# A change to a kernel

A Trainium2 kernel in raw Bass. Each change is traced through the code before it is run; then its result is given, and at the end why.

## The inputs

The reference program's inputs, by name, type and shape:

~~~text
x: float32 [8, 128, 256]
ctx_2048: float32 [8, 128, 256]
L0_xattn_ssm_kernel: float32 [16, 256]
L0_xattn_D: float32 [16]
L0_ffn_wq_gate: int32 [704, 256]
L0_ffn_s_gate: float32 [704]
L0_ffn_wq_up: int32 [704, 256]
L0_ffn_s_up: float32 [704]
L0_ffn_wq_down: int32 [256, 704]
L0_ffn_s_down: float32 [256]
~~~

## The kernel

This version passes the check below.

~~~python
from contextlib import ExitStack
import concourse.bass as bass
from concourse import mybir
F32 = mybir.dt.float32
F32R = mybir.dt.float32r
F16 = mybir.dt.float16
I32 = mybir.dt.int32
ALU = mybir.AluOpType
ACT = mybir.ActivationFunctionType
P = 128
B, H, C, L = 8, 16, 8, 256
HID = 704
ZERO_POINT = 128.0
EPS = 1e-5
HALVES = L // P
EXT = C + C // 2
GROUP = C * B
COLS = 4 * GROUP + GROUP // 2
MADE = 5 * GROUP
TILE_HEADS = P // (B * C)
TILES = H // TILE_HEADS
BLOCK_TILES = 2
BLOCK_HEADS = BLOCK_TILES * TILE_HEADS
BLOCKS = H // BLOCK_HEADS
LAST = BLOCKS - 1
ROWS = BLOCK_TILES * P
CHUNKS = -(-HID // P)
FULL = CHUNKS - 1
TAIL = HID - FULL * P
assert 2 * TAIL == P
BUFFER = [0, 1, 2, 0, 1, 2, 0, 1, 2, 0, 1, 0, 1, 0, 1, 0]
DIRECT = 4
DVE_MADE = 2
HIGH_ON_DVE = []
LOW_ON_DVE = [(LAST, 1), (LAST, 4)]
UNMERGED = 2
TWICE_MERGED = 3
EARLY_TURNS = 6
VECTOR_STATS = 2
CHANNEL = B * TILE_HEADS
SPARE = 3 * CHANNEL
BACK = 4 * P + SPARE
CROSS = BACK + 3 * (P + SPARE)
TERMS = CROSS + P
TERM_SLOTS = [0, P, 2 * P, 3 * P, BACK, BACK + P + SPARE, BACK + 2 * (P + SPARE), CROSS]
ONCE_SLOTS = [0, 2 * P, BACK, BACK + 2 * (P + SPARE)]
TWICE_SLOTS = [0, BACK]
def view(ap, offset, dims):
    return bass.AP(ap.tensor, ap.offset + offset, [list(ap.ap[0])] + [list(d) for d in dims])
def gate_lanes(t):
    return slice(0, P if t < FULL else TAIL)
def up_lanes(t):
    return slice(0, P) if t < FULL else slice(TAIL, P)
def build(nc, x, ctx_skip, taps, wg_t, s_gate, wu_t, s_up, wd_t, s_down, taps_pad, out):
    with ExitStack() as ctx:
        def sb(name, shape, dt=F32):
            return ctx.enter_context(nc.sbuf_tensor(name, shape, dt))
        def sem(name):
            return ctx.enter_context(nc.semaphore(name))
        x_sb = sb("x_sb", [P, TILES, L])
        k_skip = sb("k_skip", [P, H + H * HALVES * EXT * B])
        skip_all = k_skip[:, 0:H]
        k_ext = k_skip[:, H:].rearrange("p (h c n) -> p h c n", h=H, c=HALVES)
        products = sb("products", [P, H, HALVES * MADE])
        toeplitz = sb("toeplitz", [P, H, L])
        taps_sb = sb("taps_sb", [H, P + L])
        anti = sb("anti", [P, P])
        ident = sb("ident", [P, P])
        zeros = sb("zeros", [P, 2 * P], F16)
        minus_half = sb("minus_half", [P, 2])
        q_rows = sb("q_rows", [P, 2, L])
        q_ext = sb("q_ext", [P, 2, TILE_HEADS * HALVES * EXT * B])
        terms = sb("terms", [P, 2, HALVES * TERMS])
        f_rows = sb("f_rows", [P, 2, L])
        f_parts = sb("f_parts", [P, 2, 2, HALVES, ROWS], F16)
        stats_q = sb("stats_q", [P, TILES, 6])
        moments_q = sb("moments_q", [P, TILES, 2])
        variance_q = sb("variance_q", [P, TILES])
        minus_mean_q = sb("minus_mean_q", [P, TILES])
        spread_q = sb("spread_q", [P, TILES])
        scratch = sb("scratch", [P, 2, TILES, L])
        rstd_q = sb("rstd_q", [P, TILES])
        shift_q = sb("shift_q", [P, TILES])
        stats_f = sb("stats_f", [P, TILES, 6])
        moments_f = sb("moments_f", [P, TILES, 2])
        variance_f = sb("variance_f", [P, TILES])
        rstd_f = sb("rstd_f", [P, TILES])
        shift_f = sb("shift_f", [P, TILES])
        wg_int = sb("wg_int", [P, HALVES, HID], I32)
        wu_int = sb("wu_int", [P, HALVES, HID], I32)
        wd_int = sb("wd_int", [P, CHUNKS, L], I32)
        wgu = sb("wgu", [P, HALVES, 2 * HID], F16)
        wd = sb("wd", [P, CHUNKS, L], F32R)
        sg_sb = sb("sg_sb", [P, CHUNKS])
        su_sb = sb("su_sb", [P, CHUNKS])
        sd_sb = sb("sd_sb", [P, L])
        gate_act = sb("gate_act", [P, 2, CHUNKS, ROWS])
        hidden = sb("hidden", [P, 2, CHUNKS, ROWS])
        h_hi = sb("h_hi", [P, 2, FULL, ROWS], F32R)
        h_lo = sb("h_lo", [P, 2, FULL, ROWS], F32R)
        h_tail = sb("h_tail", [P, 2, ROWS], F32R)
        ffn_out = sb("ffn_out", [P, 2, 2, L])
        BANK = 512
        HALF0 = BANK - COLS
        conv = [ctx.enter_context(nc.psum_tensor(f"conv{n}", [P, 2 * BANK], F32)) for n in range(3)]
        turn = ctx.enter_context(nc.psum_tensor("turn", [P, BANK], F32))
        turned = turn[:, 0:L]
        down = ctx.enter_context(nc.psum_tensor("down", [P, 2, L], F32))
        zeros_ready = sem("zeros_ready")
        ident_zeroed = sem("ident_zeroed")
        half_ready = sem("half_ready")
        ident_ready = sem("ident_ready")
        anti_ready = sem("anti_ready")
        taps_loaded = sem("taps_loaded")
        taps_ready = sem("taps_ready")
        taps_stored = sem("taps_stored")
        direct_loaded = [sem("direct0_loaded"), sem("direct1_loaded"), sem("direct2_loaded")]
        direct_ready = sem("direct_ready")
        toeplitz_loaded = [sem("toeplitz4_loaded"), sem("toeplitz6_loaded"), sem("toeplitz8_loaded"), sem("toeplitz12_loaded")]
        x_loaded = [sem("x0_loaded"), sem("x1_loaded"), sem("x23_loaded"), sem("x4_loaded")]
        k_loaded = [sem("k0_loaded"), sem("k1_loaded"), sem("k2_loaded"), sem("k4_loaded"), sem("k8_loaded"), sem("k12_loaded")]
        wg_loaded, wu_loaded, wd_loaded = sem("wg_loaded"), sem("wu_loaded"), sem("wd_loaded")
        scales_loaded = sem("scales_loaded")
        w_ready, wd_ready = sem("w_ready"), sem("wd_ready")
        first_made = sem("first_made")
        squares_made = sem("squares_made")
        pairs_made = sem("pairs_made")
        conv_done = sem("conv_done")
        q_stats = sem("q_stats")
        q_moments = sem("q_moments")
        q_variance = sem("q_variance")
        q_rstd = sem("q_rstd")
        q_shift = sem("q_shift")
        q_centered = sem("q_centered")
        q_spread = sem("q_spread")
        q_pair_variance = sem("q_pair_variance")
        q_pair_rstd = sem("q_pair_rstd")
        q_normed = sem("q_normed")
        q_turned = sem("q_turned")
        q_ready = sem("q_ready")
        terms_ready = sem("terms_ready")
        wrapped = sem("wrapped")
        merged = sem("merged")
        back_merged = sem("back_merged")
        all_merged = sem("all_merged")
        summed = sem("summed")
        x1_ready = sem("x1_ready")
        f_stats = sem("f_stats")
        f_moments = sem("f_moments")
        f_variance = sem("f_variance")
        f_rstd = sem("f_rstd")
        f_shift = sem("f_shift")
        f_normed = sem("f_normed")
        f_turned = sem("f_turned")
        f_high = sem("f_high")
        f_ready = sem("f_ready")
        gate_up_done = sem("gate_up_done")
        gate_act_ready = sem("gate_act_ready")
        hidden_ready = sem("hidden_ready")
        h_hi_ready = sem("h_hi_ready")
        dve_high_ready = sem("dve_high_ready")
        pool_low_ready = sem("pool_low_ready")
        dve_low_ready = sem("dve_low_ready")
        tail_ready = sem("tail_ready")
        block_down = sem("block_down")
        last_down = sem("last_down")
        out_scaled = sem("out_scaled")
        pool_out_ready = sem("pool_out_ready")
        dve_out_ready = sem("dve_out_ready")
        out_stored = sem("out_stored")
        def wait(eng, semaphore, count):
            if count > 0:
                eng.wait_ge(semaphore, count)
        def chunk(i, t):
            return CHUNKS * i + t
        def low_on_dve(i, t):
            return (i, t) in LOW_ON_DVE
        def low_count(i, t):
            mine = low_on_dve(i, t)
            return sum(low_on_dve(j, u) == mine for j in range(i + 1) for u in range(FULL)
                       if (j, u) <= (i, t))
        def low_ready(i, t):
            return dve_low_ready if low_on_dve(i, t) else pool_low_ready
        def high_of(i, t):
            return h_hi[:, i % 2, t, :] if t < FULL else h_tail[TAIL:P, i % 2, :]
        def low_of(i, t):
            return h_lo[:, i % 2, t, :] if t < FULL else h_tail[0:TAIL, i % 2, :]
        def bank_of(i, t):
            n, half = divmod(t, 2) if i == LAST and t < 4 else (2, t % 2)
            return conv[n][:, half * BANK:(half + 1) * BANK].rearrange("p (n l) -> p n l", n=2)
        def down_of(i, r):
            return turned if i == LAST and r == 1 else down[:, r, :]
        def scaled_of(i, r):
            return down_of(i, r) if add_on_dve(i, r) else ffn_out[:, i % 2, r, :]
        def turned_q(t):
            return down[:, 0, :] if t < EARLY_TURNS else turned
        def heads_until(buffer, n):
            return max([h + 1 for h in range(n) if BUFFER[h] == buffer], default=0)
        def gate_of(i, t):
            return bank_of(i, t)[gate_lanes(t), 0, :]
        def up_of(i, t):
            return bank_of(i, t)[up_lanes(t), 1 if t < FULL else 0, :]
        def rows_of(t):
            return slice((t % BLOCK_TILES) * P, (t % BLOCK_TILES + 1) * P)
        def parts_of(t, part):
            return f_parts[:, (t // BLOCK_TILES) % 2, part, :, rows_of(t)]
        def high_on_dve(i, t):
            return (i, t) in HIGH_ON_DVE
        def high_count(i, t):
            mine = high_on_dve(i, t)
            return sum(high_on_dve(j, u) == mine for j in range(i + 1) for u in range(CHUNKS) if (j, u) <= (i, t))
        def subtract_high(eng, i, t, done):
            wait(eng, dve_high_ready if high_on_dve(i, t) else h_hi_ready, high_count(i, t))
            eng.tensor_tensor(low_of(i, t), hidden[up_lanes(t), i % 2, t, :], high_of(i, t),
                              ALU.subtract).then_inc(done, 1)
        def add_on_dve(i, r):
            return i == LAST and r == 1
        def add_count(i, r):
            mine = add_on_dve(i, r)
            return sum(add_on_dve(j, u) == mine for j in range(i + 1) for u in range(2) if (j, u) <= (i, r))
        def merge_front(eng, t):
            z = terms[:, t % 2, :]
            even = view(z, 0, [[TERMS, HALVES], [2 * P, 2], [1, P]])
            odd = view(z, P, [[TERMS, HALVES], [2 * P, 2], [1, P]])
            wait(eng, terms_ready, TILE_HEADS * (t + 1))
            eng.tensor_tensor(even, even, odd, ALU.add).then_inc(merged, 1)
        def merge_back(eng, t):
            z = terms[:, t % 2, :]
            even = view(z, BACK, [[TERMS, HALVES], [2 * (P + SPARE), 2], [1, P]])
            odd = view(z, BACK + P + SPARE, [[TERMS, HALVES], [2 * (P + SPARE), 2], [1, P]])
            wait(eng, terms_ready, TILE_HEADS * (t + 1))
            wait(eng, wrapped, t + 1)
            eng.tensor_tensor(even, even, odd, ALU.add).then_inc(back_merged, 1)
        def merge_last(eng, t):
            z = terms[:, t % 2, :]
            first = view(z, 0, [[TERMS, HALVES], [BACK, 2], [1, P]])
            second = view(z, 2 * P, [[TERMS, HALVES], [BACK + 2 * SPARE, 2], [1, P]])
            wait(eng, merged, t + 1 - UNMERGED)
            wait(eng, back_merged, t + 1 - UNMERGED)
            eng.tensor_tensor(first, first, second, ALU.add).then_inc(all_merged, 1)
        def add_ffn(eng, i, r, done):
            x1 = x_sb[:, i * BLOCK_TILES + r, :]
            wait(eng, out_scaled, 2 * i + r + 1)
            eng.tensor_tensor(x1, x1, scaled_of(i, r), ALU.add).then_inc(done, 1)
        block = ctx.enter_context(nc.Block())
        @block.sync
        def _(sp):
            def load_direct(first, last, done):
                src = bass.AP(taps.tensor, first * (P + L) + 1, [[1, P], [P + L, last - first], [1, L]])
                sp.dma_start(toeplitz[:, first:last, :], src).then_inc(done, 16)
            def load_toeplitz(first, last, done):
                src = bass.AP(taps_pad.tensor, first * (P + L) + 1, [[1, P], [P + L, last - first], [1, L]])
                sp.dma_start(toeplitz[:, first:last, :], src).then_inc(done, 16)
            def load_k(first, last, done):
                row = HALVES * EXT * B
                columns = slice(H + first * row if first else 0, H + last * row)
                sp.dma_start(k_skip[:, columns], ctx_skip[:, columns]).then_inc(done, 16)
            def load_x(first, last, done):
                sp.dma_start(x_sb[:, first:last, :],
                             x[first * P:last * P, :].rearrange("(t p) l -> p t l", p=P)).then_inc(done, 16)
            def store(i, r):
                wait(sp, dve_out_ready if add_on_dve(i, r) else pool_out_ready, add_count(i, r))
                n = i * BLOCK_TILES + r
                sp.dma_start(out[n * P:(n + 1) * P, :], x_sb[:, n, :]).then_inc(out_stored, 16)
            load_k(0, 1, k_loaded[0])
            load_direct(0, 1, direct_loaded[0])
            load_k(1, 2, k_loaded[1])
            load_direct(1, 2, direct_loaded[1])
            load_x(1, 2, x_loaded[1])
            load_k(2, 4, k_loaded[2])
            load_direct(2, 4, direct_loaded[2])
            load_x(2, 4, x_loaded[2])
            load_k(4, 8, k_loaded[3])
            sp.wait_ge(direct_loaded[2], 16)
            sp.wait_ge(taps_stored, 16)
            load_toeplitz(4, 6, toeplitz_loaded[0])
            load_toeplitz(6, 8, toeplitz_loaded[1])
            load_k(8, 12, k_loaded[4])
            load_x(4, TILES, x_loaded[3])
            load_toeplitz(8, 12, toeplitz_loaded[2])
            sp.dma_start(wg_int[:, :, :], wg_t.rearrange("(c p) n -> p c n", p=P)).then_inc(wg_loaded, 16)
            sp.dma_start(wu_int[:, :, :], wu_t.rearrange("(c p) n -> p c n", p=P)).then_inc(wu_loaded, 16)
            sp.dma_start(sg_sb[:, :], s_gate).then_inc(scales_loaded, 16)
            sp.dma_start(su_sb[:, :], s_up).then_inc(scales_loaded, 16)
            sp.dma_start(sd_sb[:, :], s_down.partition_broadcast(P)).then_inc(scales_loaded, 16)
            load_k(12, H, k_loaded[5])
            load_toeplitz(12, H, toeplitz_loaded[3])
            sp.dma_start(wd_int[:, 0:FULL, :],
                         wd_t[0:FULL * P, :].rearrange("(t p) n -> p t n", p=P)).then_inc(wd_loaded, 16)
            for lanes in (gate_lanes(FULL), up_lanes(FULL)):
                sp.dma_start(wd_int[lanes, FULL, :], wd_t[FULL * P:HID, :]).then_inc(wd_loaded, 16)
            for i in range(BLOCKS):
                store(i, 0)
                store(i, 1)
            sp.wait_ge(out_stored, 16 * TILES)
        @block.gpsimd
        def _(pool):
            def root_q(t):
                wait(pool, q_variance, t + 1)
                nc.gpsimd.tensor_tensor(rstd_q[:, t:t + 1], variance_q[:, t:t + 1], minus_half[:, 0:1],
                                        ALU.pow).then_inc(q_rstd, 1)
            def root_q_pair(t):
                wait(pool, q_pair_variance, (t - VECTOR_STATS) // 2 + 1)
                nc.gpsimd.tensor_tensor(rstd_q[:, t:t + 2], variance_q[:, t:t + 2], minus_half[:, :],
                                        ALU.pow).then_inc(q_pair_rstd, 1)
            def root_f(t):
                wait(pool, f_variance, t + 1)
                nc.gpsimd.tensor_tensor(rstd_f[:, t:t + 1], variance_f[:, t:t + 1], minus_half[:, 0:1],
                                        ALU.pow).then_inc(f_rstd, 1)
            def add_skip_to_taps():
                nc.gpsimd.tensor_tensor(taps_sb[:, P:P + 1], taps_sb[:, P:P + 1], taps_sb[:, 0:1],
                                        ALU.add).then_inc(taps_ready, 1)
            def pairs(n, first, last):
                k = k_ext[:, n, first:last, :]
                halves = last - first
                nc.gpsimd.tensor_tensor(
                    view(products[:, n:n + 1], first * MADE + GROUP, [[MADE, halves], [GROUP, 4], [1, GROUP]]),
                    view(k, 0, [[EXT * B, halves], [0, 4], [1, GROUP]]),
                    view(k, B, [[EXT * B, halves], [B, 4], [1, GROUP]]), ALU.mult).then_inc(pairs_made, halves)
            def low(i, t):
                subtract_high(nc.gpsimd, i, t, pool_low_ready)
            def add(i, r):
                add_ffn(nc.gpsimd, i, r, pool_out_ready)
            nc.gpsimd.memset(anti[:, :], 0.0).then_inc(ident_zeroed, 1)
            nc.gpsimd.memset(ident[:, :], 0.0).then_inc(ident_zeroed, 1)
            nc.gpsimd.memset(minus_half[:, :], -0.5).then_inc(half_ready, 1)
            pool.wait_ge(ident_zeroed, 2)
            nc.gpsimd.affine_select(out=anti[:, :], in_=anti[:, :], compare_op=ALU.not_equal, fill=1.0,
                                    base=1 - P, pattern=[[1, P]], channel_multiplier=1).then_inc(anti_ready, 1)
            nc.gpsimd.affine_select(out=ident[:, :], in_=ident[:, :], compare_op=ALU.not_equal, fill=1.0,
                                    base=0, pattern=[[-1, P]], channel_multiplier=1).then_inc(ident_ready, 1)
            pool.wait_ge(half_ready, 1)
            root_q(0)
            pool.wait_ge(taps_loaded, 16)
            add_skip_to_taps()
            pool.wait_ge(k_loaded[2], 16)
            pairs(2, 0, 1)
            pairs(2, 1, 2)
            root_q(1)
            pairs(3, 0, 1)
            pairs(3, 1, 2)
            root_q_pair(2)
            pool.wait_ge(k_loaded[3], 16)
            pairs(4, 0, 2)
            pairs(5, 0, 2)
            pairs(6, 0, 2)
            pairs(7, 0, 2)
            pool.wait_ge(k_loaded[4], 16)
            pairs(8, 0, 2)
            root_q_pair(4)
            merge_front(nc.gpsimd, 2)
            root_f(0)
            pairs(9, 0, 2)
            root_f(1)
            pairs(10, 0, 2)
            root_q_pair(6)
            pairs(11, 0, 2)
            merge_front(nc.gpsimd, 3)
            pool.wait_ge(k_loaded[5], 16)
            pairs(12, 0, 2)
            root_f(2)
            merge_front(nc.gpsimd, 4)
            low(0, 0)
            low(0, 1)
            low(0, 2)
            root_f(3)
            pairs(13, 0, 2)
            pairs(14, 0, 2)
            pairs(15, 0, 2)
            merge_front(nc.gpsimd, 5)
            root_f(4)
            low(0, 3)
            low(0, 4)
            merge_front(nc.gpsimd, 6)
            root_f(5)
            low(1, 0)
            low(1, 1)
            low(1, 2)
            add(0, 0)
            low(1, 3)
            merge_front(nc.gpsimd, 7)
            root_f(6)
            low(1, 4)
            root_f(7)
            low(2, 0)
            low(2, 1)
            add(0, 1)
            low(2, 2)
            add(1, 0)
            add(1, 1)
            low(2, 3)
            low(2, 4)
            low(3, 0)
            low(3, 2)
            low(3, 3)
            add(2, 0)
            add(2, 1)
            add(3, 0)
        @block.scalar
        def _(act):
            def squares(n):
                nc.scalar.activation(
                    view(products[:, n:n + 1], 0, [[MADE, HALVES], [1, GROUP]]),
                    view(k_ext[:, n:n + 1], 0, [[EXT * B, HALVES], [1, GROUP]]), ACT.Square).then_inc(squares_made, 1)
            def center_q(t):
                act.wait_ge(x_loaded[t // 2 + 1 if t < 4 else 3], 16)
                nc.scalar.activation(scratch[:, 0, t, :], x_sb[:, t, :], ACT.Copy, scale=-1.0 / L,
                                     accum_out=minus_mean_q[:, t:t + 1]).then_inc(q_centered, 1)
            def spread_of_q(t):
                wait(act, q_centered, t + 1 - VECTOR_STATS)
                nc.scalar.activation(scratch[:, 1, t, :], x_sb[:, t, :], ACT.Square, bias=minus_mean_q[:, t:t + 1],
                                     accum_out=spread_q[:, t:t + 1]).then_inc(q_spread, 1)
            def norm_q(t):
                wait(act, q_shift, t + 1)
                nc.scalar.activation(q_rows[:, t % 2, :], x_sb[:, t, :], ACT.Identity, bias=shift_q[:, t:t + 1],
                                     scale=rstd_q[:, t:t + 1]).then_inc(q_normed, 1)
            def norm_f(t):
                wait(act, f_shift, t + 1)
                nc.scalar.activation(f_rows[:, t % 2, :], x_sb[:, t, :], ACT.Identity, bias=shift_f[:, t:t + 1],
                                     scale=rstd_f[:, t:t + 1]).then_inc(f_normed, 1)
            def evict_q(t):
                wait(act, q_turned, t + 1)
                wait(act, terms_ready, TILE_HEADS * (t - 1))
                o, src = q_ext[:, t % 2, :], turned_q(t)
                half, head = EXT * B, HALVES * EXT * B
                nc.scalar.activation(
                    view(o, 0, [[head, TILE_HEADS], [half, HALVES], [1, C * B]]),
                    view(src, 0, [[1, TILE_HEADS], [P, HALVES], [TILE_HEADS, C * B]]), ACT.Copy)
                nc.scalar.activation(
                    view(o, C * B, [[head, TILE_HEADS], [half, HALVES], [1, 4 * B]]),
                    view(src, 0, [[1, TILE_HEADS], [P, HALVES], [TILE_HEADS, 4 * B]]),
                    ACT.Copy).then_inc(q_ready, 1)
            def wrap(t):
                z = terms[:, t % 2, :]
                slots = [[TERMS, HALVES], [P + SPARE + CHANNEL, 3], [1, 3 * CHANNEL]]
                wait(act, terms_ready, TILE_HEADS * (t + 1))
                nc.scalar.activation(view(z, BACK - 2 * CHANNEL, slots), view(z, BACK - 2 * CHANNEL + P, slots),
                                     ACT.Copy).then_inc(wrapped, 1)
            def high_f(t):
                wait(act, f_turned, t + 1)
                nc.scalar.activation(parts_of(t, 0), turned.rearrange("p (c l) -> p c l", c=HALVES), ACT.Copy).then_inc(f_high, 1)
            def gate(i, t):
                wait(act, gate_up_done, chunk(i, t) + 1)
                nc.scalar.activation(gate_act[up_lanes(t), i % 2, t, :], gate_of(i, t), ACT.Silu,
                                     scale=sg_sb[gate_lanes(t), t:t + 1]).then_inc(gate_act_ready, 1)
            def hidden_high(i, t):
                wait(act, hidden_ready, chunk(i, t) + 1)
                nc.scalar.activation(high_of(i, t), hidden[up_lanes(t), i % 2, t, :], ACT.Copy).then_inc(h_hi_ready, 1)
            def convert(weights, integers):
                return nc.scalar.activation(weights, integers, ACT.Copy, bias=-ZERO_POINT)
            def convert_gate():
                act.wait_ge(wg_loaded, 16)
                convert(wgu[:, :, 0:HID], wg_int[:, :, :])
            def convert_up():
                act.wait_ge(wu_loaded, 16)
                convert(wgu[:, :, HID + TAIL:], wu_int[:, :, 0:FULL * P])
                convert(wgu[:, :, HID:HID + TAIL], wu_int[:, :, FULL * P:]).then_inc(w_ready, 1)
            def convert_down():
                act.wait_ge(wd_loaded, 3 * 16)
                convert(wd[:, :, :], wd_int[:, :, :]).then_inc(wd_ready, 1)
            act.dma_start(x_sb[:, 0, :], x[0:P, :]).then_inc(x_loaded[0], 16)
            act.dma_start(taps_sb[:, :], taps).then_inc(taps_loaded, 16)
            nc.scalar.preload_act_table(ACT.Silu)
            norm_q(0)
            evict_q(0)
            center_q(2)
            center_q(3)
            spread_of_q(2)
            spread_of_q(3)
            act.wait_ge(taps_ready, 1)
            act.dma_start(taps_pad, taps_sb[:, :]).then_inc(taps_stored, 16)
            act.wait_ge(k_loaded[2], 16)
            squares(2)
            squares(3)
            norm_q(1)
            evict_q(1)
            wrap(0)
            center_q(4)
            center_q(5)
            spread_of_q(4)
            spread_of_q(5)
            act.wait_ge(k_loaded[3], 16)
            squares(4)
            norm_q(2)
            squares(5)
            evict_q(2)
            squares(6)
            squares(7)
            wrap(1)
            center_q(6)
            center_q(7)
            spread_of_q(6)
            spread_of_q(7)
            wrap(2)
            norm_q(3)
            convert_gate()
            norm_q(4)
            evict_q(3)
            act.wait_ge(k_loaded[4], 16)
            squares(8)
            squares(9)
            norm_f(0)
            convert_up()
            norm_f(1)
            high_f(0)
            squares(10)
            evict_q(4)
            norm_q(5)
            squares(11)
            wrap(3)
            high_f(1)
            act.wait_ge(k_loaded[5], 16)
            squares(12)
            convert_down()
            act.wait_ge(scales_loaded, 3 * 16)
            gate(0, 0)
            wrap(4)
            gate(0, 1)
            evict_q(5)
            hidden_high(0, 0)
            squares(13)
            norm_q(6)
            hidden_high(0, 1)
            evict_q(6)
            gate(0, 2)
            norm_f(2)
            gate(0, 3)
            hidden_high(0, 2)
            squares(14)
            squares(15)
            wrap(5)
            gate(0, 4)
            high_f(2)
            norm_f(3)
            gate(0, 5)
            high_f(3)
            norm_q(7)
            gate(1, 0)
            hidden_high(0, 3)
            evict_q(7)
            hidden_high(0, 4)
            wrap(6)
            gate(1, 1)
            hidden_high(0, 5)
            norm_f(4)
            gate(1, 2)
            high_f(4)
            gate(1, 3)
            hidden_high(1, 0)
            hidden_high(1, 1)
            hidden_high(1, 2)
            norm_f(5)
            gate(1, 4)
            hidden_high(1, 3)
            high_f(5)
            gate(1, 5)
            wrap(7)
            gate(2, 0)
            hidden_high(1, 4)
            gate(2, 1)
            hidden_high(1, 5)
            hidden_high(2, 0)
            norm_f(6)
            gate(2, 2)
            hidden_high(2, 1)
            gate(2, 3)
            high_f(6)
            norm_f(7)
            hidden_high(2, 2)
            gate(2, 4)
            hidden_high(2, 3)
            high_f(7)
            gate(2, 5)
            hidden_high(2, 4)
            hidden_high(2, 5)
            gate(3, 0)
            gate(3, 1)
            hidden_high(3, 0)
            gate(3, 2)
            hidden_high(3, 1)
            gate(3, 3)
            hidden_high(3, 2)
            hidden_high(3, 3)
            gate(3, 4)
            gate(3, 5)
            hidden_high(3, 4)
            hidden_high(3, 5)
        @block.vector
        def _(dve):
            def direct(n):
                dve.scalar_tensor_tensor(out=toeplitz[:, n, 0:P], in0=anti[:, :], scalar=skip_all[:, n:n + 1],
                                         in1=toeplitz[:, n, 0:P], op0=ALU.mult, op1=ALU.add).then_inc(direct_ready, 1)
            def all_products(n, first, last):
                k = k_ext[:, n, first:last, :]
                halves = last - first
                dve.tensor_tensor(view(products[:, n:n + 1], first * MADE, [[MADE, halves], [GROUP, 5], [1, GROUP]]),
                                  view(k, 0, [[EXT * B, halves], [0, 5], [1, GROUP]]),
                                  view(k, 0, [[EXT * B, halves], [B, 5], [1, GROUP]]),
                                  ALU.mult).then_inc(first_made, halves)
            def stats_of_q(t):
                dve.bn_stats(stats_q[:, t, :], x_sb[:, t, :]).then_inc(q_stats, 1)
            def moments_of_q(t):
                wait(dve, q_stats, t + 1)
                dve.bn_aggr(moments_q[:, t, :], stats_q[:, t, :]).then_inc(q_moments, 1)
            def variance_of_q(t):
                wait(dve, q_moments, t + 1)
                dve.tensor_scalar(variance_q[:, t:t + 1], moments_q[:, t, 1:2], EPS, None,
                                  ALU.add).then_inc(q_variance, 1)
            def variance_of_q_pair(t):
                wait(dve, q_spread, t + 2 - VECTOR_STATS)
                dve.tensor_scalar(variance_q[:, t:t + 2], spread_q[:, t:t + 2], 1.0 / L, EPS, ALU.mult,
                                  ALU.add).then_inc(q_pair_variance, 1)
            def shift_of_q(t):
                if t >= VECTOR_STATS:
                    wait(dve, q_pair_rstd, (t - VECTOR_STATS) // 2 + 1)
                    dve.tensor_scalar(shift_q[:, t:t + 1], minus_mean_q[:, t:t + 1], rstd_q[:, t:t + 1], None,
                                      ALU.mult).then_inc(q_shift, 1)
                    return
                wait(dve, q_rstd, t + 1)
                dve.tensor_scalar(shift_q[:, t:t + 1], moments_q[:, t, 0:1], rstd_q[:, t:t + 1], -1.0,
                                  ALU.mult, ALU.mult).then_inc(q_shift, 1)
            def add_sum(t):
                x1 = x_sb[:, t, :]
                wait(dve, summed, t + 1)
                dve.tensor_tensor(x1, x1, turned, ALU.add).then_inc(x1_ready, 1)
            def stats_of_f(t):
                wait(dve, x1_ready, t + 1)
                dve.bn_stats(stats_f[:, t, :], x_sb[:, t, :]).then_inc(f_stats, 1)
            def moments_of_f(t):
                wait(dve, f_stats, t + 1)
                dve.bn_aggr(moments_f[:, t, :], stats_f[:, t, :]).then_inc(f_moments, 1)
            def variance_of_f(t):
                wait(dve, f_moments, t + 1)
                dve.tensor_scalar(variance_f[:, t:t + 1], moments_f[:, t, 1:2], EPS, None,
                                  ALU.add).then_inc(f_variance, 1)
            def shift_of_f(t):
                wait(dve, f_rstd, t + 1)
                dve.tensor_scalar(shift_f[:, t:t + 1], moments_f[:, t, 0:1], rstd_f[:, t:t + 1], -1.0,
                                  ALU.mult, ALU.mult).then_inc(f_shift, 1)
            def low_f(t):
                wait(dve, f_high, t + 1)
                dve.tensor_tensor(parts_of(t, 1), turned.rearrange("p (c l) -> p c l", c=HALVES), parts_of(t, 0), ALU.subtract).then_inc(f_ready, 1)
            def multiply_terms(n):
                t, h = divmod(n, TILE_HEADS)
                wait(dve, conv_done, n + 1)
                if h == 0:
                    wait(dve, q_ready, t + 1)
                    wait(dve, summed, t - 1)
                y = conv[BUFFER[n]][:, :]
                q = q_ext[:, t % 2, :]
                z = terms[:, t % 2, :]
                half = EXT * B
                q0 = h * HALVES * half
                to = TILE_HEADS
                dve.tensor_tensor(view(z, h, [[TERMS, HALVES], [P, 4], [to, GROUP]]),
                                  view(y, HALF0, [[COLS, HALVES], [GROUP, 4], [1, GROUP]]),
                                  view(q, q0, [[half, HALVES], [B, 4], [1, GROUP]]), ALU.mult)
                dve.tensor_tensor(view(z, h + BACK + CHANNEL,
                                       [[TERMS, HALVES], [P + SPARE + CHANNEL, 3], [to, GROUP]]),
                                  view(y, HALF0 + GROUP, [[COLS, HALVES], [GROUP, 3], [1, GROUP]]),
                                  view(q, q0, [[half, HALVES], [0, 3], [1, GROUP]]), ALU.mult)
                dve.tensor_tensor(view(z, h + CROSS, [[TERMS, HALVES], [4 * CHANNEL, 2], [to, 4 * B]]),
                                  view(y, HALF0 + 4 * GROUP, [[COLS, HALVES], [0, 2], [1, 4 * B]]),
                                  view(q, q0 + 4 * B, [[half, HALVES], [4 * B, 2], [1, 4 * B]]),
                                  ALU.mult).then_inc(terms_ready, 1)
            def hidden_units(i, t):
                wait(dve, gate_act_ready, chunk(i, t) + 1)
                lanes = up_lanes(t)
                dve.scalar_tensor_tensor(out=hidden[lanes, i % 2, t, :], in0=up_of(i, t), scalar=su_sb[lanes, t:t + 1],
                                         in1=gate_act[lanes, i % 2, t, :], op0=ALU.mult,
                                         op1=ALU.mult).then_inc(hidden_ready, 1)
            def hidden_high_dve(i, t):
                wait(dve, hidden_ready, chunk(i, t) + 1)
                dve.tensor_copy(high_of(i, t), hidden[up_lanes(t), i % 2, t, :]).then_inc(dve_high_ready, 1)
            def low(i, t):
                subtract_high(dve, i, t, tail_ready if t == FULL else dve_low_ready)
            def scale_out(i, r):
                if i == LAST:
                    wait(dve, last_down, r + 1)
                elif r == 0:
                    wait(dve, block_down, i + 1)
                dve.tensor_tensor(scaled_of(i, r), down_of(i, r), sd_sb[:, :], ALU.mult).then_inc(out_scaled, 1)
            dve.memset(zeros[:, :], 0.0).then_inc(zeros_ready, 1)
            dve.wait_ge(x_loaded[0], 16)
            stats_of_q(0)
            moments_of_q(0)
            variance_of_q(0)
            dve.wait_ge(k_loaded[0], 16)
            all_products(0, 0, 1)
            shift_of_q(0)
            dve.wait_ge(anti_ready, 1)
            dve.wait_ge(direct_loaded[0], 16)
            direct(0)
            all_products(0, 1, 2)
            dve.wait_ge(k_loaded[1], 16)
            all_products(1, 0, 1)
            dve.wait_ge(direct_loaded[1], 16)
            direct(1)
            all_products(1, 1, 2)
            dve.wait_ge(x_loaded[1], 16)
            stats_of_q(1)
            moments_of_q(1)
            variance_of_q(1)
            multiply_terms(0)
            dve.wait_ge(direct_loaded[2], 16)
            direct(2)
            direct(3)
            shift_of_q(1)
            multiply_terms(1)
            variance_of_q_pair(2)
            shift_of_q(2)
            multiply_terms(2)
            multiply_terms(3)
            add_sum(0)
            stats_of_f(0)
            variance_of_q_pair(4)
            multiply_terms(4)
            moments_of_f(0)
            multiply_terms(5)
            shift_of_q(3)
            shift_of_q(4)
            variance_of_f(0)
            add_sum(1)
            merge_back(dve, 2)
            stats_of_f(1)
            moments_of_f(1)
            variance_of_f(1)
            shift_of_q(5)
            shift_of_f(0)
            add_sum(2)
            multiply_terms(6)
            stats_of_f(2)
            shift_of_f(1)
            moments_of_f(2)
            variance_of_q_pair(6)
            multiply_terms(7)
            low_f(0)
            multiply_terms(8)
            low_f(1)
            variance_of_f(2)
            multiply_terms(9)
            merge_back(dve, 3)
            dve.wait_ge(scales_loaded, 3 * 16)
            hidden_units(0, 0)
            merge_last(dve, 3)
            shift_of_q(6)
            merge_back(dve, 4)
            hidden_units(0, 1)
            shift_of_f(2)
            shift_of_q(7)
            add_sum(3)
            multiply_terms(10)
            stats_of_f(3)
            merge_last(dve, 4)
            moments_of_f(3)
            hidden_units(0, 2)
            variance_of_f(3)
            multiply_terms(11)
            add_sum(4)
            hidden_units(0, 3)
            shift_of_f(3)
            stats_of_f(4)
            hidden_units(0, 4)
            low_f(2)
            multiply_terms(12)
            low_f(3)
            moments_of_f(4)
            hidden_units(0, 5)
            merge_back(dve, 5)
            multiply_terms(13)
            merge_last(dve, 5)
            variance_of_f(4)
            hidden_units(1, 0)
            merge_back(dve, 6)
            shift_of_f(4)
            hidden_units(1, 1)
            add_sum(5)
            multiply_terms(14)
            stats_of_f(5)
            hidden_units(1, 2)
            moments_of_f(5)
            merge_last(dve, 6)
            variance_of_f(5)
            low_f(4)
            low(0, 5)
            shift_of_f(5)
            add_sum(6)
            hidden_units(1, 3)
            scale_out(0, 0)
            scale_out(0, 1)
            multiply_terms(15)
            hidden_units(1, 4)
            low_f(5)
            hidden_units(1, 5)
            stats_of_f(6)
            merge_back(dve, 7)
            moments_of_f(6)
            merge_last(dve, 7)
            hidden_units(2, 0)
            variance_of_f(6)
            hidden_units(2, 1)
            add_sum(7)
            shift_of_f(6)
            stats_of_f(7)
            moments_of_f(7)
            variance_of_f(7)
            low(1, 5)
            hidden_units(2, 2)
            shift_of_f(7)
            scale_out(1, 0)
            scale_out(1, 1)
            low_f(6)
            hidden_units(2, 3)
            low_f(7)
            hidden_units(2, 4)
            hidden_units(2, 5)
            hidden_units(3, 0)
            low(2, 5)
            hidden_units(3, 1)
            hidden_units(3, 2)
            low(3, 1)
            hidden_units(3, 3)
            scale_out(2, 0)
            scale_out(2, 1)
            hidden_units(3, 4)
            hidden_units(3, 5)
            low(3, 4)
            low(3, 5)
            scale_out(3, 0)
            scale_out(3, 1)
            add_ffn(dve, 3, 1, dve_out_ready)
        @block.tensor
        def _(pe):
            def turn_q(t, free, count):
                wait(pe, q_normed, t + 1)
                wait(pe, free, count)
                for c in range(HALVES):
                    done = nc.tensor.transpose(turned_q(t)[:, c * P:(c + 1) * P], q_rows[:, t % 2, c * P:(c + 1) * P],
                                               ident[:, :])
                done.then_inc(q_turned, 1)
            def turn_f(t, free, count):
                wait(pe, f_normed, t + 1)
                wait(pe, free, count)
                for c in range(HALVES):
                    done = nc.tensor.transpose(turned[:, c * P:(c + 1) * P], f_rows[:, t % 2, c * P:(c + 1) * P],
                                               ident[:, :])
                done.then_inc(f_turned, 1)
            def sum_terms(t, free, count):
                if t < UNMERGED:
                    wait(pe, terms_ready, TILE_HEADS * (t + 1))
                elif t < TWICE_MERGED:
                    wait(pe, merged, t + 1 - UNMERGED)
                    wait(pe, back_merged, t + 1 - UNMERGED)
                else:
                    wait(pe, all_merged, t + 1 - TWICE_MERGED)
                wait(pe, wrapped, t + 1)
                wait(pe, free, count)
                z = terms[:, t % 2, :]
                for c in range(HALVES):
                    slots = TERM_SLOTS if t < UNMERGED else ONCE_SLOTS if t < TWICE_MERGED else TWICE_SLOTS
                    for n, slot in enumerate(slots):
                        done = nc.tensor.matmul(turned[:, c * P:(c + 1) * P], view(z, c * TERMS + slot, [[1, P]]),
                                                ident[:, :], is_transpose=True, start=(n == 0),
                                                stop=(n == len(slots) - 1))
                done.then_inc(summed, 1)
            def wait_for_products(n, halves):
                if n < DVE_MADE:
                    pe.wait_ge(first_made, HALVES * n + halves)
                else:
                    pe.wait_ge(pairs_made, HALVES * (n - DVE_MADE) + halves)
                    pe.wait_ge(squares_made, n + 1 - DVE_MADE)
            def convolve_across(n):
                wait_for_products(n, 1)
                if n < DIRECT:
                    pe.wait_ge(direct_loaded[n if n < 2 else n // 2 + 1], 16)
                else:
                    pe.wait_ge(toeplitz_loaded[n // 2 - 2 if n < 8 else n // 4], 16)
                wait(pe, terms_ready, heads_until(BUFFER[n], n))
                nc.tensor.matmul(conv[BUFFER[n]][:, BANK:BANK + COLS], toeplitz[:, n, P:L], products[:, n, 0:COLS],
                                 start=True, stop=False)
            def convolve_within(n):
                wait_for_products(n, HALVES)
                if n < DIRECT:
                    pe.wait_ge(direct_ready, n + 1)
                y = conv[BUFFER[n]]
                within = toeplitz[:, n, 0:P]
                nc.tensor.matmul(y[:, BANK:BANK + COLS], within, products[:, n, MADE:MADE + COLS],
                                 start=False, stop=True)
                nc.tensor.matmul(y[:, HALF0:BANK], within, products[:, n, 0:COLS],
                                 start=True, stop=True).then_inc(conv_done, 1)
            def convolve(n):
                convolve_across(n)
                convolve_within(n)
            def gates(i, t):
                if t == 0:
                    wait(pe, f_ready, BLOCK_TILES * (i + 1))
                if chunk(i, t) < 2:
                    wait(pe, terms_ready, heads_until(2, H))
                elif i < LAST:
                    wait(pe, hidden_ready, chunk(i, t) - 1)
                elif t < 4:
                    wait(pe, terms_ready, H)
                else:
                    wait(pe, hidden_ready, chunk(i, t - 4) - 1)
                starts = (t * P, HID + TAIL + t * P) if t < FULL else (t * P,)
                for n, column in enumerate(starts):
                    for c in range(HALVES):
                        for part in range(2):
                            done = nc.tensor.matmul(bank_of(i, t)[:, n, :], wgu[:, c, column:column + P],
                                                    f_parts[:, i % 2, part, c, :], start=(c == 0 and part == 0),
                                                    stop=(c == HALVES - 1 and part == 1))
                done.then_inc(gate_up_done, 1)
            def wait_for_parts(i, t):
                if t == FULL:
                    wait(pe, tail_ready, i + 1)
                else:
                    wait(pe, low_ready(i, t), low_count(i, t))
                if t == 0:
                    wait(pe, wd_ready, 1)
                    wait(pe, q_ready, EARLY_TURNS)
                    wait(pe, out_scaled, 2 * i)
            def down_rows(i, t, r):
                parts = (high_of(i, t), low_of(i, t)) if t < FULL else (h_tail[:, i % 2, :],)
                for n, part in enumerate(parts):
                    own = t == 0 and n == 0 and (i == LAST or r == 0)
                    done = nc.tensor.matmul(down_of(i, r), part[:, r * P:(r + 1) * P], wd[:, t, :],
                                            start=own, stop=(t == FULL), skip_group_check=True)
                return done
            def downs(i, t):
                wait_for_parts(i, t)
                down_rows(i, t, 0)
                done = down_rows(i, t, 1)
                if t == FULL:
                    done.then_inc(block_down, 1)
            def downs_last(t, r):
                wait_for_parts(LAST, t)
                done = down_rows(LAST, t, r)
                if t == FULL:
                    done.then_inc(last_down, 1)
            def fill(bank, count):
                for n in range(count):
                    nc.tensor.matmul(bank, zeros[:, 0:P], zeros[:, :], start=True, stop=True)
            pe.wait_ge(zeros_ready, 1)
            fill(turn[:, 0:2 * P], 17)
            convolve_across(0)
            pe.wait_ge(ident_ready, 1)
            turn_q(0, q_ready, 0)
            convolve_within(0)
            convolve_across(1)
            convolve_within(1)
            convolve_across(2)
            convolve_within(2)
            turn_q(1, q_ready, 1)
            convolve_across(3)
            convolve_within(3)
            sum_terms(0, q_ready, 0)
            turn_q(2, q_ready, 2)
            convolve_across(4)
            convolve_within(4)
            convolve_across(5)
            convolve_within(5)
            sum_terms(1, x1_ready, 1)
            convolve_across(6)
            convolve_within(6)
            convolve_across(7)
            turn_q(3, q_ready, 3)
            sum_terms(2, x1_ready, 2)
            convolve_within(7)
            turn_q(4, q_ready, 4)
            turn_f(0, x1_ready, 3)
            convolve(8)
            convolve(9)
            turn_f(1, f_ready, 1)
            convolve(10)
            pe.wait_ge(w_ready, 1)
            gates(0, 0)
            gates(0, 1)
            turn_q(5, q_ready, 5)
            convolve(11)
            sum_terms(3, f_ready, 2)
            gates(0, 2)
            turn_q(6, x1_ready, 4)
            gates(0, 3)
            convolve(12)
            sum_terms(4, q_ready, 7)
            gates(0, 4)
            downs(0, 0)
            turn_f(2, x1_ready, 5)
            downs(0, 1)
            gates(0, 5)
            downs(0, 2)
            turn_f(3, f_ready, 3)
            convolve(13)
            gates(1, 0)
            turn_q(7, f_ready, 4)
            gates(1, 1)
            convolve(14)
            sum_terms(5, q_ready, 8)
            gates(1, 2)
            turn_f(4, x1_ready, 6)
            gates(1, 3)
            downs(0, 3)
            convolve(15)
            sum_terms(6, f_ready, 5)
            downs(0, 4)
            downs(0, 5)
            gates(1, 4)
            turn_f(5, x1_ready, 7)
            downs(1, 0)
            gates(1, 5)
            downs(1, 1)
            downs(1, 2)
            gates(2, 0)
            gates(2, 1)
            downs(1, 3)
            sum_terms(7, f_ready, 6)
            gates(2, 2)
            gates(2, 3)
            downs(1, 4)
            downs(1, 5)
            turn_f(6, x1_ready, 8)
            gates(2, 4)
            downs(2, 0)
            turn_f(7, f_ready, 7)
            gates(2, 5)
            downs(2, 1)
            downs(2, 2)
            gates(3, 0)
            gates(3, 1)
            gates(3, 2)
            gates(3, 3)
            downs(2, 3)
            downs(2, 4)
            downs(2, 5)
            gates(3, 4)
            gates(3, 5)
            downs(3, 0)
            downs(3, 1)
            downs(3, 2)
            downs_last(3, 0)
            downs_last(4, 0)
            downs_last(5, 0)
            downs_last(3, 1)
            downs_last(4, 1)
            downs_last(5, 1)
def kernel(x, ctx_2048, L0_xattn_ssm_kernel, L0_xattn_D, L0_ffn_wq_gate, L0_ffn_s_gate, L0_ffn_wq_up,
           L0_ffn_s_up, L0_ffn_wq_down, L0_ffn_s_down):
    import numpy as np
    import concourse.bacc as bacc
    from concourse.bass_utils import run_bass_kernel_spmd
    rows = np.asarray(x).reshape(B, TILES, TILE_HEADS, C, L).transpose(1, 3, 0, 2, 4).reshape(TILES * P, L)
    k = np.asarray(ctx_2048).reshape(B, H, C, HALVES, P)[..., ::-1].transpose(4, 1, 3, 2, 0)
    k = np.concatenate([k, k[:, :, :, :4]], axis=3).reshape(P, H * HALVES * EXT * B)
    skip = np.asarray(L0_xattn_D)
    k = np.concatenate([np.broadcast_to(skip, (P, H)), k], axis=1)
    taps = np.zeros((H, P + L), np.asarray(L0_xattn_ssm_kernel).dtype)
    taps[:, 0] = skip
    taps[:, P:] = np.asarray(L0_xattn_ssm_kernel)
    def columns(s, lanes):
        s = np.asarray(s)
        placed = np.zeros((P, CHUNKS), s.dtype)
        placed[:, :FULL] = s[:FULL * P].reshape(FULL, P).T
        placed[lanes, FULL] = s[FULL * P:]
        return placed
    arrays = {
        "x": rows,
        "ctx_skip": k,
        "taps": taps,
        "wg_t": np.asarray(L0_ffn_wq_gate).T,
        "s_gate": columns(L0_ffn_s_gate, gate_lanes(FULL)),
        "wu_t": np.asarray(L0_ffn_wq_up).T,
        "s_up": columns(L0_ffn_s_up, up_lanes(FULL)),
        "wd_t": np.asarray(L0_ffn_wq_down).T,
        "s_down": np.asarray(L0_ffn_s_down),
    }
    arrays = {name: np.ascontiguousarray(a) for name, a in arrays.items()}
    nc = bacc.Bacc("TRN2", target_bir_lowering=False, num_devices=1)
    args = [nc.dram_tensor(name, a.shape, mybir.dt.from_np(a.dtype), kind="ExternalInput").ap()
            for name, a in arrays.items()]
    taps_pad = nc.dram_tensor("taps_pad", (H, P + L), F32).ap()
    out = nc.dram_tensor("out", (H * B * C, L), F32, kind="ExternalOutput").ap()
    build(nc, *args, taps_pad, out)
    got = run_bass_kernel_spmd(nc, [arrays], core_ids=[0]).results[0]["out"]
    return np.asarray(got).reshape(TILES, C, B, TILE_HEADS, L).transpose(2, 0, 3, 1, 4).reshape(B, H * C, L)
~~~

## The check

Each version is built for the chip and then run in the instruction-level simulator with its race detector on. The run must end, and the outputs must be finite and agree with the reference within bounds. A version can fail by a data race, a semaphore race, a deadlock, NaN or inf, wrong values, a read of memory that it has not written, or a refusal by the build. The simulator fills memory that was never written with NaN and refuses most reads of bytes that still belong to an earlier tile.

## Change 1, to the kernel above

~~~diff
--- before.py
+++ after.py
@@ -29,11 +29,11 @@
 TAIL = HID - FULL * P
 assert 2 * TAIL == P
 BUFFER = [0, 1, 2, 0, 1, 2, 0, 1, 2, 0, 1, 0, 1, 0, 1, 0]
-DIRECT = 4
+DIRECT = 8
 DVE_MADE = 2
 HIGH_ON_DVE = []
 LOW_ON_DVE = [(LAST, 1), (LAST, 4)]
-UNMERGED = 2
+UNMERGED = 0
 TWICE_MERGED = 3
 EARLY_TURNS = 6
 VECTOR_STATS = 2
@@ -114,9 +114,10 @@
         taps_loaded = sem("taps_loaded")
         taps_ready = sem("taps_ready")
         taps_stored = sem("taps_stored")
-        direct_loaded = [sem("direct0_loaded"), sem("direct1_loaded"), sem("direct2_loaded")]
+        direct_loaded = [sem("direct0_loaded"), sem("direct1_loaded"), sem("direct2_loaded"), sem("direct4_loaded"),
+                         sem("direct6_loaded")]
         direct_ready = sem("direct_ready")
-        toeplitz_loaded = [sem("toeplitz4_loaded"), sem("toeplitz6_loaded"), sem("toeplitz8_loaded"), sem("toeplitz12_loaded")]
+        toeplitz_loaded = [sem("toeplitz8_loaded"), sem("toeplitz12_loaded")]
         x_loaded = [sem("x0_loaded"), sem("x1_loaded"), sem("x23_loaded"), sem("x4_loaded")]
         k_loaded = [sem("k0_loaded"), sem("k1_loaded"), sem("k2_loaded"), sem("k4_loaded"), sem("k8_loaded"), sem("k12_loaded")]
         wg_loaded, wu_loaded, wd_loaded = sem("wg_loaded"), sem("wu_loaded"), sem("wd_loaded")
@@ -271,20 +272,21 @@
             load_direct(2, 4, direct_loaded[2])
             load_x(2, 4, x_loaded[2])
             load_k(4, 8, k_loaded[3])
+            sp.wait_ge(direct_loaded[1], 16)
+            load_direct(4, 6, direct_loaded[3])
+            load_direct(6, 8, direct_loaded[4])
             sp.wait_ge(direct_loaded[2], 16)
-            sp.wait_ge(taps_stored, 16)
-            load_toeplitz(4, 6, toeplitz_loaded[0])
-            load_toeplitz(6, 8, toeplitz_loaded[1])
             load_k(8, 12, k_loaded[4])
             load_x(4, TILES, x_loaded[3])
-            load_toeplitz(8, 12, toeplitz_loaded[2])
+            sp.wait_ge(taps_stored, 16)
+            load_toeplitz(8, 12, toeplitz_loaded[0])
             sp.dma_start(wg_int[:, :, :], wg_t.rearrange("(c p) n -> p c n", p=P)).then_inc(wg_loaded, 16)
             sp.dma_start(wu_int[:, :, :], wu_t.rearrange("(c p) n -> p c n", p=P)).then_inc(wu_loaded, 16)
             sp.dma_start(sg_sb[:, :], s_gate).then_inc(scales_loaded, 16)
             sp.dma_start(su_sb[:, :], s_up).then_inc(scales_loaded, 16)
             sp.dma_start(sd_sb[:, :], s_down.partition_broadcast(P)).then_inc(scales_loaded, 16)
             load_k(12, H, k_loaded[5])
-            load_toeplitz(12, H, toeplitz_loaded[3])
+            load_toeplitz(12, H, toeplitz_loaded[1])
             sp.dma_start(wd_int[:, 0:FULL, :],
                          wd_t[0:FULL * P, :].rearrange("(t p) n -> p t n", p=P)).then_inc(wd_loaded, 16)
             for lanes in (gate_lanes(FULL), up_lanes(FULL)):
@@ -344,10 +346,12 @@
             pairs(4, 0, 2)
             pairs(5, 0, 2)
             pairs(6, 0, 2)
+            merge_front(nc.gpsimd, 0)
             pairs(7, 0, 2)
             pool.wait_ge(k_loaded[4], 16)
             pairs(8, 0, 2)
             root_q_pair(4)
+            merge_front(nc.gpsimd, 1)
             merge_front(nc.gpsimd, 2)
             root_f(0)
             pairs(9, 0, 2)
@@ -708,21 +712,29 @@
             shift_of_q(1)
             multiply_terms(1)
             variance_of_q_pair(2)
+            dve.wait_ge(direct_loaded[3], 16)
+            direct(4)
+            direct(5)
             shift_of_q(2)
+            merge_back(dve, 0)
             multiply_terms(2)
             multiply_terms(3)
             add_sum(0)
             stats_of_f(0)
             variance_of_q_pair(4)
+            merge_back(dve, 1)
             multiply_terms(4)
             moments_of_f(0)
             multiply_terms(5)
+            dve.wait_ge(direct_loaded[4], 16)
+            direct(6)
             shift_of_q(3)
             shift_of_q(4)
             variance_of_f(0)
             add_sum(1)
             merge_back(dve, 2)
             stats_of_f(1)
+            direct(7)
             moments_of_f(1)
             variance_of_f(1)
             shift_of_q(5)
@@ -874,7 +886,7 @@
                 if n < DIRECT:
                     pe.wait_ge(direct_loaded[n if n < 2 else n // 2 + 1], 16)
                 else:
-                    pe.wait_ge(toeplitz_loaded[n // 2 - 2 if n < 8 else n // 4], 16)
+                    pe.wait_ge(toeplitz_loaded[n // 4 - 2], 16)
                 wait(pe, terms_ready, heads_until(BUFFER[n], n))
                 nc.tensor.matmul(conv[BUFFER[n]][:, BANK:BANK + COLS], toeplitz[:, n, P:L], products[:, n, 0:COLS],
                                  start=True, stop=False)
~~~

### Trace

1. The diff hunk by hunk.
- Constants: `DIRECT` 4→8, `UNMERGED` 2→0.
- Semaphores: `direct_loaded` has five entries, `toeplitz_loaded` two; the total is unchanged.
- SP: heads 4..7 of `toeplitz` come through `load_direct` from `taps`; the `taps_stored` wait moves below `load_k(8, 12)` and `load_x(4, TILES)`.
- Pool: `merge_front` 0 and 1 are added on `terms`, `merged`.
- DVE: `direct(4..7)`, two `direct_loaded` waits, and `merge_back` 0 and 1 are added.
- PE: the `toeplitz_loaded` index is now `n // 4 - 2`.

2. Load indices. `convolve_across` uses `n if n < 2 else n // 2 + 1`: heads 0,1→0,1; 2,3→2; 4,5→3; 6,7→4. SP increments [3] for `load_direct(4, 6)` and [4] for `load_direct(6, 8)`. Heads 8..11 give 8//4-2=0 and heads 12..15 give 1, matching the two `load_toeplitz` calls. Each semaphore takes one DMA of 16 and is waited at 16, so no partial count from another DMA can meet it.

3. Do heads 4..7 get the right values? `taps` holds skip at index 0, zeros to P-1, then the kernel. `toeplitz[p, n, l]` is `taps[n][1+p+l]`. `anti` is 1 where p+l=P-1, which is index P, so `direct(n)` adds skip to that element. The old route had `taps_sb[:, P:P + 1]` plus skip, the same element. The across half reads 1+p+l with l≥P, index at least P+1, with no skip in either route. The values agree.

4. Is every `direct` ordered? `direct(4)` and `direct(5)` follow `dve.wait_ge(direct_loaded[3], 16)`; `direct(6)` and `direct(7)` follow the wait on [4]. `skip_all` arrived with `k_loaded[0]` and `anti` with `anti_ready`, both waited on earlier by DVE. `convolve_within(n)` waits `direct_ready` n+1, and DVE issues 0..7 in order, so count 8 means head 7. The across matmul reads columns P:L while `direct` writes 0:P; these are disjoint.

5. The moved SP wait. `load_toeplitz(8, 12)` reads `taps_pad` and still stands after `sp.wait_ge(taps_stored, 16)`; `load_toeplitz(12, H)` is later on the same sequencer, past that wait. The loads now above it read only external inputs. Heads 4..7 no longer touch `taps_pad`.

6. Merge counts with `UNMERGED` 0. Tiles 0, 1, 2 wait `merged` and `back_merged` at 1, 2, 3. Pool issues `merge_front` 0,1,2,3,... and DVE issues `merge_back` 0,1,2,3,..., one increment each. Tile 3's `merge_last` waits for 4, the fourth merge. Tile 7 waits for 8, and eight exist. `all_merged` keeps t+1-3, with `merge_last` from 3 on. Each semaphore has one incrementing engine, so no other increment can meet a wait.

7. Slot arithmetic for tile 0. CHANNEL=16, SPARE=48, BACK=560, CROSS=1088. The front merge touches 0..511. `wrap` writes 528..575, 720..767, 912..959, and reads 656..703, 848..895, 1040..1087. Nothing there meets the front merge on Pool. The back merge adds 736..863 into 560..687 and 1088..1215 into 912..1039. `multiply_terms` writes 576..703, 768..895, 960..1087 and 1088..1215, and `wrap` supplies the missing heads of the three back slots, so all bytes are written. `merge_back` waits `terms_ready` 2 and `wrapped` 1. PE then uses `ONCE_SLOTS` = 0, 256, 560, 912, exactly the sums of the eight old slots.

8. Could tile 2 overwrite `terms[:, 0]` while tile 0 is merging? `multiply_terms(4)` waits `summed` at t-1=1; `sum_terms(0)` waits both merge semaphores and `wrapped`. Pool's read and write therefore finish first. Tile 3 over tile 1 waits `summed` 2 the same way. The removed PE `terms_ready` wait is covered because both merges waited on it.

9. Does `merge_back(dve, 0)` hang? It needs `wrap(0)`, which follows `evict_q(1)`, which needs `turn_q(1)`. PE reaches that after `convolve_within(2)`, needing `direct_ready` 3; DVE did `direct(2)` earlier. `norm_q(1)` needs `shift_of_q(1)`, also earlier, and `wrap(0)` needs `terms_ready` 2 from `multiply_terms(1)`. The wait on `direct_loaded[3]` needs only SP past `direct_loaded[1]`. The chain finishes.

10. `add_sum(0)` needs `sum_terms(0)`, hence Pool's `merge_front(0)`. Pool before it needs `root_q_pair(2)`, fed by `variance_of_q_pair(2)` ahead on DVE, and `k_loaded[3]`, issued by SP with no wait before it. PE before it needs head 3: `direct_ready` 4 and four pair increments. All are available.

11. `merge_back(dve, 1)` needs `wrap(1)`, which stands behind `evict_q(2)` on ACT, which needs `turn_q(2)` on PE, now after the longer `sum_terms(0)`. That sum needs `merged` 1, `back_merged` 1, `wrapped` 1, all before. `norm_q(2)` needs `shift_of_q(2)`, placed before `merge_back(dve, 0)`. ACT's `center_q(4)` needs `x_loaded[3]`, reachable after `direct_loaded[2]`. No edge returns to DVE beyond `multiply_terms(3)`.

12. `add_sum(1)` needs `merge_front(1)`, behind `root_q_pair(4)`; its input `variance_of_q_pair(4)` stands before `merge_back(dve, 1)`. `shift_of_q(4)` needs only that root. `direct(6)` stands before `add_sum(1)`, and PE needs it after `sum_terms(1)`. `direct(7)` follows `stats_of_f(1)`; PE needs count 8 in `convolve_within(7)`, after `sum_terms(2)`, whose `back_merged` 3 and `x1_ready` 2 come earlier on DVE. `merge_front(2)` waits `terms_ready` 6, given by `multiply_terms(5)` before `add_sum(1)`. Nothing circles.

13. Legality. `direct` is the same SBUF form as for heads 0..3. Pool merges touch only SBUF; the Trainium skill's PSUM page bars Pool from PSUM, and `terms` is not there. Consecutive Pool instructions do not order its cores, by the skill's GPSIMD reference, but `merge_front` 0, 1 and 2 hand nothing to one another except the rewritten `terms[:, 0]`, ordered by step 8. PSUM use of `turned` is unchanged: tile 1 waits `x1_ready` 1, tile 2 waits 2.

14. Weighing: no fault was found. The riskiest new access is Pool's in-place `merge_front(nc.gpsimd, 0)` against the reuse of `terms[:, 0]` by head 4; `wait(dve, summed, t - 1)` together with PE's `wait(pe, merged, t + 1 - UNMERGED)` closes it. The second risk, the DVE–ACT–PE–Pool cycle around `merge_back(dve, 1)`, unwinds. The forecast is a pass.

Verdict before the run: it passes the check (chance of passing: 95 in 100).

### Result

The version passed the check.

## Why change 1 passed

A near version failed with a data race:

~~~text
RaceCondition: Single-core race (core 0)
READ(terms) without proper synchronization with prior op WRITE(terms) which is Pool instruction #28, but this READ is only synchronized with Pool instructions through #26.
Prior Instruction I-137 :  PL TensorTensor wait:S[terms_ready]>=4 out=[dt.float32@terms_set+2432:[[4864, 128], [1216, 2], [256, 2], [1, 128]]] in=[dt.float32@terms_set+2432:[[4864, 128], [1216, 2], [256, 2], [1, 128]], dt.float32@terms_set+2560:[[4864, 128], [1216, 2], [256, 2], [1, 128]]] op=AluOpType.add  update:S[merged]++1
[cut]
~~~

From that version to this one (the hunks that bear on the fault; 8 others are left out):

~~~diff
--- before.py
+++ after.py
@@ -350,7 +352,7 @@
             pairs(8, 0, 2)
             root_q_pair(4)
+            merge_front(nc.gpsimd, 1)
             merge_front(nc.gpsimd, 2)
             root_f(0)
-            merge_front(nc.gpsimd, 1)
             pairs(9, 0, 2)
             root_f(1)
~~~

The easiest place to break is the count on `merged`. With `UNMERGED = 0`, `sum_terms(1)` waits `merged` at 2, and that count covers tile 1 only if `merge_front` of tile 1 is among the first two that Pool issues. The line that keeps it is `merge_front(nc.gpsimd, 1)` directly ahead of `merge_front(nc.gpsimd, 2)`.

The near version issued 2, then `root_f(0)`, then 1, so tile 2's merge made the second increment. The message fits. Its write starts at 2432 = 2 × 1216, slot 1 of `terms`, and waits `terms_ready` at 4, so it is `merge_front` of tile 1, Pool #28. The reader is ordered only through #26, two Pool instructions earlier, which is `merge_front` of tile 2. The reader is not printed; likely it is the first transpose of `sum_terms(1)`.

The deciding rule comes from the code and the message: a counting wait covers only the instructions up to the one whose increment reaches the count. In the passing version counts 1, 2 and 3 fall to tiles 0, 1 and 2, and DVE issues `merge_back` in the same order. On a chip neither version was run.

The trace in hindsight. Step 6 decided it, by listing Pool's order "0,1,2,3" against waits of 1, 2, 3. Its closing reason is false: "one incrementing engine, so no other increment can meet a wait". The near version has one incrementing engine too, and tile 2's increment meets tile 1's wait; the order of issue is what protects. Step 11 says "the longer `sum_terms(0)`": it issues 4 slots × 2 halves = 8 transposes, against 16 before; only its waits grew. The pass settles, for the simulator, the doubts about the cycle around `merge_back(dve, 1)` and the reuse of `terms[:, 0]`, which step 14 ranked above the count.

To carry over. When a change adds producers to a counting semaphore whose wait is computed from a tile index, list the producers in issue order and check that the n-th increment belongs to the tile waiting for n, even when one engine makes them all.
